# A change to a kernel

A Trainium2 kernel in Tile. Each change is traced through the code before it is run; then its result is given, and at the end why.

## The inputs

The reference program's inputs, by name, type and shape:

~~~text
x: float32 [4, 1024, 512]
ctx_1024: float32 [4, 1024, 512]
L0_xattn_Wq: float32 [512, 512]
L0_xattn_Wk: float32 [512, 512]
L0_xattn_Wv: float32 [512, 512]
L0_xattn_bv: float32 [512]
L0_xattn_Wo: float32 [512, 512]
L0_xattn_bo: float32 [512]
L0_ffn_controller: float32 [512, 32, 4]
L0_ffn_f1: float32 [512, 32, 4, 32]
L0_ffn_bias: float32 [32, 4, 32]
L0_ffn_f2: float32 [32, 4, 32, 512]
~~~

## The kernel

This version passes the check below.

~~~python
import math
from collections import deque
from contextlib import ExitStack
import concourse.bass as bass
import concourse.tile as tile
from concourse import mybir
from concourse.bass import ds, ts
from concourse.masks import make_identity
from concourse._compat import with_exitstack
F32 = mybir.dt.float32
BF16 = mybir.dt.bfloat16
AF = mybir.ActivationFunctionType
ALU = mybir.AluOpType
AX = mybir.AxisListType
PSUM = bass.MemoryType.PSUM
P = 128
EPS = 1e-5
NEG = -3.0e38
def layernorm_stats(nc, pool, x, n, eps_exp):
    stats = pool.tile([P, n, 6], F32, tag="ln_stats", name="ln_stats")
    mv = pool.tile([P, n, 2], F32, tag="ln_mv", name="ln_mv")
    rstd = pool.tile([P, n], F32, tag="ln_rstd", name="ln_rstd")
    for i in range(n):
        nc.vector.bn_stats(stats[:, i, :], x[:, i, :])
        nc.vector.bn_aggr(mv[:, i, :], stats[:, i, :])
    nc.vector.tensor_scalar_add(rstd, mv[:, :, 1], EPS)
    nc.gpsimd.tensor_tensor(rstd, rstd, eps_exp[:, :n], ALU.pow)
    return mv, rstd
@with_exitstack
def attention_phase(ctx: ExitStack, tc, consts, x, ctxT, wqT, wkT, wvT, bv, woT, bo, x2_dram):
    nc = tc.nc
    ident, ident16, mhalf = consts
    B, D, S = ctxT.shape
    H, HD = 16, 32
    NC = D // P
    NT = S // P
    HT = NT // 2
    HS = S // 2
    scale = 1.0 / math.sqrt(HD)
    wpool = ctx.enter_context(tc.tile_pool(name="attn_w", bufs=1))
    cpool = ctx.enter_context(tc.tile_pool(name="attn_ctx", bufs=2))
    kvpool = ctx.enter_context(tc.tile_pool(name="attn_kv", bufs=2))
    qpool = ctx.enter_context(tc.tile_pool(name="attn_q", bufs=2))
    ppool = ctx.enter_context(tc.tile_pool(name="attn_p", bufs=3))
    spool = ctx.enter_context(tc.tile_pool(name="attn_small", bufs=4))
    opool = ctx.enter_context(tc.tile_pool(name="attn_out", bufs=2))
    ps_s = ctx.enter_context(tc.tile_pool(name="ps_s", bufs=2, space=PSUM))
    ps_t = ctx.enter_context(tc.tile_pool(name="ps_t", bufs=2, space=PSUM))
    ps_av = ctx.enter_context(tc.tile_pool(name="ps_av", bufs=1, space=PSUM))
    ps_m = ctx.enter_context(tc.tile_pool(name="ps_m", bufs=1, space=PSUM))
    weights = {}
    def load_weight(key, src):
        w = wpool.tile([P, NC, D], F32, tag=f"w_{key}", name=f"w_{key}")
        nc.sync.dma_start(w, src.rearrange("(c p) n -> p c n", p=P))
        weights[key] = w
    x_t = x.rearrange("b (h t p) d -> b h p t d", p=P, t=HT)
    def load_x(b, half):
        xt = qpool.tile([P, HT, D], F32, tag="xt", name=f"xt_{b}_{half}")
        nc.sync.dma_start(xt, x_t[b, half])
        return xt
    def load_ctx(b, half):
        ct = cpool.tile([P, NC, HS], F32, tag="ct", name=f"ct_{b}_{half}")
        nc.sync.dma_start(ct, ctxT[b, :, ts(half, HS)].rearrange("(c p) t -> p c t", p=P))
        return ct
    xt0 = load_x(0, 0)
    load_weight("k", wkT)
    ct0 = load_ctx(0, 0)
    load_weight("v", wvT)
    load_weight("q", wqT)
    bv_sb = wpool.tile([P, D], F32, tag="bv", name="bv_sb")
    nc.sync.dma_start(bv_sb, bv.partition_broadcast(P))
    bo_sb = wpool.tile([P, D], F32, tag="bo", name="bo_sb")
    nc.sync.dma_start(bo_sb, bo.partition_broadcast(P))
    load_weight("o", woT)
    masks = []
    for name, base in (("first", 0), ("strict", -1)):
        m = wpool.tile([P, P], BF16, tag=f"mask_{name}", name=f"mask_{name}")
        nc.gpsimd.memset(m, 0.0)
        nc.gpsimd.affine_select(
            out=m, in_=m, compare_op=ALU.is_ge, fill=NEG, base=base,
            pattern=[[-(P + 2), P]], channel_multiplier=P + 1,
        )
        masks.append(m)
    kv = {}
    def kv_steps(b, first_ct=None):
        def begin():
            kT = kvpool.tile([P, NC, S], F32, tag="kT", name=f"kT_{b}")
            v = kvpool.tile([P, NT, D], F32, tag="v", name=f"v_{b}")
            cts = [first_ct if first_ct is not None else load_ctx(b, 0), load_ctx(b, 1)]
            kv[b] = (kT, v, cts)
        def k_step(half, hc):
            kT, _, cts = kv[b]
            pk = ps_m.tile([P, 512], F32, tag="pm", name=f"pk_{b}_{half}_{hc}")
            for c in range(NC):
                nc.tensor.matmul(
                    pk, lhsT=weights["k"][:, c, ts(hc, P)], rhs=cts[half][:, c, :],
                    start=(c == 0), stop=(c == NC - 1),
                )
            nc.vector.tensor_copy(kT[:, hc, ts(half, HS)], pk)
        def v_step(half, t):
            _, v, cts = kv[b]
            pv = ps_m.tile([P, 512], F32, tag="pm", name=f"pv_{b}_{half}_{t}")
            for c in range(NC):
                nc.tensor.matmul(
                    pv, lhsT=cts[half][:, c, ts(t, P)], rhs=weights["v"][:, c, :],
                    start=(c == 0), stop=(c == NC - 1),
                )
            nc.vector.tensor_tensor(v[:, half * HT + t, :], pv, bv_sb, ALU.add)
        steps = [begin]
        for half in range(2):
            steps += [lambda half=half, hc=hc: k_step(half, hc) for hc in range(NC)]
            steps += [lambda half=half, t=t: v_step(half, t) for t in range(HT)]
        return steps
    qs = {}
    def q_steps(b, half, xt=None):
        def begin():
            t = load_x(b, half) if xt is None else xt
            mv, rstd = layernorm_stats(nc, spool, t, HT, mhalf)
            xnT = qpool.tile([P, NC, HS], F32, tag="xnT", name=f"xnT_{b}_{half}", bufs=1)
            qT = qpool.tile([P, NC, HS], F32, tag="qT", name=f"qT_{b}_{half}")
            qs[b, half] = (t, mv, rstd, xnT, qT)
        def n_step(i):
            t, mv, rstd, xnT, _ = qs[b, half]
            xn = qpool.tile([P, D], F32, tag="xn", name=f"xn_{b}_{half}_{i}")
            nc.vector.tensor_scalar(
                xn, t[:, i, :], mv[:, i, 0:1], rstd[:, i : i + 1], ALU.subtract, ALU.mult
            )
            px = ps_m.tile([P, NC, P], F32, tag="pm", name=f"px_{b}_{half}_{i}")
            for c in range(NC):
                nc.tensor.transpose(px[:, c, :], xn[:, ts(c, P)], ident)
            nc.vector.tensor_copy(xnT[:, :, ts(i, P)], px)
        def q_step(hc):
            _, _, _, xnT, qT = qs[b, half]
            pq = ps_m.tile([P, 512], F32, tag="pm", name=f"pq_{b}_{half}_{hc}")
            for c in range(NC):
                nc.tensor.matmul(
                    pq, lhsT=weights["q"][:, c, ts(hc, P)], rhs=xnT[:, c, :],
                    start=(c == 0), stop=(c == NC - 1),
                )
            nc.scalar.activation(qT[:, hc, :], pq, AF.Copy, scale=scale)
        steps = [begin]
        steps += [lambda i=i: n_step(i) for i in range(HT)]
        steps += [lambda hc=hc: q_step(hc) for hc in range(NC)]
        return steps
    def softmax_rows(b, half, i, h):
        kT, qT = kv[b][0], qs[b, half][4]
        it = half * HT + i
        w = (it + 1) * P
        hc, r = h // 4, ds((h % 4) * HD, HD)
        tag = f"{b}_{it}_{h}"
        sc = ps_s.tile([P, S], F32, tag="sc", name=f"sc_{tag}")
        for c0 in range(0, w, 512):
            n = min(512, w - c0)
            last = c0 + n == w
            nc.tensor.matmul(
                sc[:, ds(c0, n)], lhsT=qT[r, hc, ts(i, P)], rhs=kT[r, hc, ds(c0, n)],
                start=True, stop=not last,
            )
        nc.tensor.matmul(
            sc[:, ds(it * P, P)], lhsT=ident16, rhs=masks[0 if it == 0 else 1],
            start=False, stop=True,
        )
        nm = spool.tile([P, 1], F32, tag="nm", name=f"nm_{tag}")
        nc.vector.tensor_reduce(nm, sc[:, :w], AX.X, ALU.max, negate=True)
        pr = ppool.tile([P, S], F32, tag="pr", name=f"pr_{tag}")
        rs = spool.tile([P, 1], F32, tag="rs", name=f"rs_{tag}")
        nc.scalar.activation(pr[:, :w], sc[:, :w], AF.Exp, bias=nm, scale=1.0, accum_out=rs)
        rr = spool.tile([P, 1], F32, tag="rr", name=f"rr_{tag}")
        nc.vector.reciprocal(rr, rs)
        nc.vector.tensor_scalar_mul(pr[:, :w], pr[:, :w], rr)
        return pr
    def weigh_values(b, half, i, h, pr, av):
        v = kv[b][1]
        it = half * HT + i
        r = ds((h % 4) * HD, HD)
        tag = f"{b}_{it}_{h}"
        pT = ppool.tile([P, NT, P], F32, tag="pT", name=f"pT_{tag}")
        for j0 in range(0, it + 1, 4):
            n = min(4, it + 1 - j0)
            pt = ps_t.tile([P, 4, P], F32, tag="pt", name=f"pt_{tag}_{j0}")
            for j in range(n):
                nc.tensor.transpose(pt[:, j, :], pr[:, ts(j0 + j, P)], ident)
            if h % 4 == 0:
                nc.vector.tensor_copy(pT[:, ds(j0, n), :], pt[:, :n, :])
            else:
                nc.scalar.copy(pT[:, ds(j0, n), :], pt[:, :n, :])
        for j in range(it + 1):
            nc.tensor.matmul(
                av[r, h // 4, :], lhsT=v[:, j, ts(h, HD)], rhs=pT[:, j, :],
                start=(j == 0), stop=(j == it),
            )
    def finish_rows(b, half, i, av):
        xt = qs[b, half][0]
        it = half * HT + i
        tag = f"{b}_{it}"
        atT = opool.tile([P, NC, P], F32, tag="atT", name=f"atT_{tag}")
        nc.scalar.copy(atT, av)
        po = ps_m.tile([P, 512], F32, tag="pm", name=f"po_{tag}")
        for c in range(NC):
            nc.tensor.matmul(
                po, lhsT=atT[:, c, :], rhs=weights["o"][:, c, :],
                start=(c == 0), stop=(c == NC - 1),
            )
        x2 = opool.tile([P, D], F32, tag="x2", name=f"x2_{tag}")
        nc.vector.tensor_tensor(x2, po, bo_sb, ALU.add)
        nc.gpsimd.tensor_tensor(x2, x2, xt[:, i, :], ALU.add)
        nc.gpsimd.dma_start(x2_dram[ds(b * S + it * P, P), :], x2)
    def prepare_steps(u):
        b, half = divmod(u, 2)
        steps = kv_steps(b) if half == 0 else []
        return steps + q_steps(b, half)
    for step in kv_steps(0, ct0) + q_steps(0, 0, xt0):
        step()
    behind = deque()
    for u in range(2 * B):
        b, half = divmod(u, 2)
        ahead = deque(prepare_steps(u + 1) if u + 1 < 2 * B else [])
        n_ahead, at_head = len(ahead), 0
        for i in range(HT):
            av = ps_av.tile([P, NC, P], F32, tag="av", name=f"av_{u}_{i}")
            for h in range(H):
                pr = softmax_rows(b, half, i, h)
                if len(behind) == 2:
                    behind.popleft()()
                def values(b=b, half=half, i=i, h=h, pr=pr, av=av):
                    weigh_values(b, half, i, h, pr, av)
                    if h == H - 1:
                        finish_rows(b, half, i, av)
                behind.append(values)
                at_head += 1
                while ahead and (n_ahead - len(ahead)) * HT * H < at_head * n_ahead:
                    ahead.popleft()()
    while behind:
        behind.popleft()()
@with_exitstack
def ffn_phase(ctx: ExitStack, tc, consts, x2_dram, ctrl, f1, biasT, f2, tie, out, y_dram):
    nc = tc.nc
    ident, _, mhalf = consts
    N, D = x2_dram.shape
    ES, F, T = 128, 32, 32
    G = N // T
    NT = N // P
    NC = D // P
    NQ = ES // 4
    GH = G // 2
    keep = ctx.enter_context(tc.tile_pool(name="ffn_keep", bufs=1))
    permT = keep.tile([ES, N], F32, tag="permT", name="permT")
    inner = keep.tile([P, NQ, G], F32, tag="inner", name="inner")
    bias_sb = keep.tile([P, NQ], F32, tag="bias", name="bias_sb")
    nc.sync.dma_start(bias_sb, biasT)
    with ExitStack() as first:
        rows = first.enter_context(tc.tile_pool(name="ffn_rows", bufs=1))
        xn = rows.tile([P, NT, D], F32, tag="xn2", name="xn2")
        perm = rows.tile([P, NT, ES], F32, tag="perm", name="perm")
        with ExitStack() as routing:
            rpool = routing.enter_context(tc.tile_pool(name="ffn_route", bufs=2))
            rw = routing.enter_context(tc.tile_pool(name="ffn_route_w", bufs=1))
            ps_x = routing.enter_context(tc.tile_pool(name="ps_x", bufs=3, space=PSUM))
            ps_l = routing.enter_context(tc.tile_pool(name="ps_l", bufs=2, space=PSUM))
            ctrl_sb = rw.tile([P, NC, ES], F32, tag="ctrl", name="ctrl_sb")
            nc.sync.dma_start(ctrl_sb, ctrl.rearrange("(c p) e -> p c e", p=P))
            tie_sb = rw.tile([P, T], F32, tag="tie", name="tie_sb")
            nc.sync.dma_start(tie_sb, tie)
            NB = 4
            for q in range(NT // NB):
                xt = rpool.tile([P, NB, D], F32, tag="xt", name=f"xt2_{q}")
                nc.sync.dma_start(
                    xt, x2_dram[ts(q, NB * P), :].rearrange("(t p) d -> p t d", p=P)
                )
                mv, rstd = layernorm_stats(nc, rpool, xt, NB, mhalf)
                xnT = rpool.tile([P, NC, NB * P], F32, tag="xnT", name=f"xnT2_{q}")
                for i in range(NB):
                    t = q * NB + i
                    nc.vector.tensor_scalar(
                        xn[:, t, :], xt[:, i, :], mv[:, i, 0:1], rstd[:, i : i + 1],
                        ALU.subtract, ALU.mult,
                    )
                    px = ps_x.tile([P, NC, P], F32, tag="px", name=f"px2_{t}")
                    for c in range(NC):
                        nc.tensor.transpose(px[:, c, :], xn[:, t, ts(c, P)], ident)
                    nc.scalar.copy(xnT[:, :, ts(i, P)], px)
                pl = ps_l.tile([ES, NB * P], F32, tag="pl", name=f"pl_{q}")
                for c in range(NC):
                    nc.tensor.matmul(
                        pl, lhsT=ctrl_sb[:, c, :], rhs=xnT[:, c, :],
                        start=(c == 0), stop=(c == NC - 1),
                    )
                ng = NB * P // T
                lg = rpool.tile([ES, ng, T], F32, tag="lg", name=f"lg_{q}")
                nc.vector.tensor_tensor(
                    lg, pl.rearrange("e (g t) -> e g t", t=T),
                    tie_sb.unsqueeze(1).to_broadcast([ES, ng, T]), ALU.add,
                )
                mx = rpool.tile([ES, ng], F32, tag="mx", name=f"mx_{q}")
                nc.vector.tensor_reduce(mx, lg, AX.X, ALU.max)
                nc.vector.tensor_tensor(
                    permT[:, ts(q, NB * P)].rearrange("e (g t) -> e g t", t=T), lg,
                    mx.unsqueeze(2).to_broadcast([ES, ng, T]), ALU.is_equal,
                )
                pp = ps_x.tile([P, NB, ES], F32, tag="px", name=f"pp_{q}")
                for i in range(NB):
                    nc.tensor.transpose(pp[:, i, :], permT[:, ts(q * NB + i, P)], ident)
                nc.scalar.copy(perm[:, ts(q, NB), :], pp)
        dpool = first.enter_context(tc.tile_pool(name="ffn_disp", bufs=2))
        f1pool = first.enter_context(tc.tile_pool(name="ffn_f1", bufs=4))
        ps_d = first.enter_context(tc.tile_pool(name="ps_d", bufs=4, space=PSUM))
        ps_i = first.enter_context(tc.tile_pool(name="ps_i", bufs=4, space=PSUM))
        TH = NT // 2
        QB = NQ // 4
        for half in range(2):
            pis = [
                ps_i.tile([P, QB, GH], F32, tag="pi", name=f"pi_{half}_{k}") for k in range(4)
            ]
            for c in range(NC):
                f1s = []
                for k in range(4):
                    f1k = f1pool.tile([P, QB * P], F32, tag="f1", name=f"f1_{half}_{c}_{k}")
                    nc.sync.dma_start(f1k, f1[ts(c, P), ts(k, QB * P)])
                    f1s.append(f1k)
                disp = dpool.tile([P, ES, GH], F32, tag="disp", name=f"disp_{half}_{c}")
                disp_v = disp.rearrange("p e (t r) -> p r t e", r=4)
                for tb in range(TH // 4):
                    pds = [
                        ps_d.tile([P, 4, ES], F32, tag="pd", name=f"pd_{half}_{c}_{tb}_{r}")
                        for r in range(4)
                    ]
                    for i in range(4):
                        t = half * TH + tb * 4 + i
                        for r in range(4):
                            nc.tensor.matmul(
                                pds[r][:, i, :],
                                lhsT=xn[ts(r, T), t, ts(c, P)],
                                rhs=perm[ts(r, T), t, :],
                                start=True, stop=True,
                            )
                    for r in range(4):
                        dst = disp_v[:, r, ts(tb, 4), :]
                        if r % 2 == 0:
                            nc.vector.tensor_copy(dst, pds[r])
                        else:
                            nc.scalar.copy(dst, pds[r])
                for k in range(4):
                    for q in range(QB):
                        for j in range(4):
                            es = (k * QB + q) * 4 + j
                            nc.tensor.matmul(
                                pis[k][ts(j, F), q, :],
                                lhsT=f1s[k][:, ds((q * 4 + j) * F, F)],
                                rhs=disp[:, es, :],
                                start=(c == 0 and q == 0), stop=(c == NC - 1),
                                skip_group_check=True,
                            )
            for k in range(4):
                for q in range(QB):
                    nq = k * QB + q
                    nc.scalar.activation(
                        inner[:, nq, ts(half, GH)], pis[k][:, q, :], AF.Relu,
                        bias=bias_sb[:, nq : nq + 1],
                    )
    with ExitStack() as second:
        f2pool = second.enter_context(tc.tile_pool(name="ffn_f2", bufs=2))
        ypool = second.enter_context(tc.tile_pool(name="ffn_y", bufs=3))
        gpool = second.enter_context(tc.tile_pool(name="ffn_g", bufs=4))
        xpool = second.enter_context(tc.tile_pool(name="ffn_x", bufs=3))
        ps_y = second.enter_context(tc.tile_pool(name="ps_y", bufs=6, space=PSUM))
        ps_o = second.enter_context(tc.tile_pool(name="ps_o", bufs=2, space=PSUM))
        for qb in range(NQ // 8):
            f2b = f2pool.tile([P, 8, D], F32, tag="f2", name=f"f2_{qb}")
            nc.sync.dma_start(f2b, f2[ts(qb, 8 * P), :].rearrange("(q p) d -> p q d", p=P))
            for qi in range(8):
                q = qb * 8 + qi
                y = ypool.tile([G, 4, D], F32, tag="y", name=f"y_{q}")
                for j in range(4):
                    py = ps_y.tile([G, D], F32, tag="py", name=f"py_{q}_{j}")
                    nc.tensor.matmul(
                        py, lhsT=inner[ts(j, F), q, :], rhs=f2b[ts(j, F), qi, :],
                        start=True, stop=True,
                    )
                    if j % 2 == 0:
                        nc.vector.tensor_copy(y[:, j, :], py)
                    else:
                        nc.scalar.copy(y[:, j, :], py)
                nc.gpsimd.dma_start(y_dram[:, ts(q, 4), :], y)
        for t in range(NT):
            yg = gpool.tile([ES, 4, D], F32, tag="yg", name=f"yg_{t}")
            nc.sync.dma_start(yg, y_dram[ts(t, 4), :, :].rearrange("g e d -> e g d"))
            xt = xpool.tile([P, D], F32, tag="xr", name=f"xr_{t}")
            nc.sync.dma_start(xt, x2_dram[ts(t, P), :])
            po = ps_o.tile([P, D], F32, tag="po", name=f"po2_{t}")
            for r in range(4):
                nc.tensor.matmul(
                    po[ts(r, T), :], lhsT=permT[:, ds(t * P + r * T, T)], rhs=yg[:, r, :],
                    start=True, stop=True,
                )
            ot = xpool.tile([P, D], F32, tag="ot", name=f"ot_{t}")
            nc.vector.tensor_tensor(ot, po, xt, ALU.add)
            nc.gpsimd.dma_start(out[ts(t, P), :], ot)
@with_exitstack
def xattn_ffn(ctx: ExitStack, tc, x, ctxT, wqT, wkT, wvT, bv, woT, bo, ctrl, f1, biasT, f2, tie, out):
    nc = tc.nc
    B, S, D = x.shape
    N = B * S
    cpool = ctx.enter_context(tc.tile_pool(name="consts", bufs=1))
    dram = ctx.enter_context(tc.tile_pool(name="scratch", bufs=1, space=bass.MemoryType.DRAM))
    ident = cpool.tile([P, P], F32, tag="ident", name="ident")
    make_identity(nc, ident)
    ident16 = cpool.tile([P, P], BF16, tag="ident16", name="ident16")
    nc.vector.tensor_copy(ident16, ident)
    mhalf = cpool.tile([P, 4], F32, tag="mhalf", name="mhalf")
    nc.gpsimd.memset(mhalf, -0.5)
    consts = (ident, ident16, mhalf)
    x2_dram = dram.tile([N, D], F32, tag="x2d", name="x2_dram")
    y_dram = dram.tile([N // 32, 128, D], F32, tag="yd", name="y_dram")
    attention_phase(tc, consts, x, ctxT, wqT, wkT, wvT, bv, woT, bo, x2_dram)
    ffn_phase(tc, consts, x2_dram, ctrl, f1, biasT, f2, tie, out, y_dram)
def kernel(**inputs):
    import numpy as np
    import concourse.bacc as bacc
    from concourse.bass_utils import run_bass_kernel_spmd
    a = {k.replace("L0_", ""): np.asarray(v) for k, v in inputs.items()}
    B, S, D = a["x"].shape
    tie = np.arange(32, dtype=np.float32) * (np.float32(1e-6) / np.float32(31))
    arrays = {
        "x": a["x"],
        "ctxT": a["ctx_1024"].transpose(0, 2, 1),
        "wqT": a["xattn_Wq"].T,
        "wkT": a["xattn_Wk"].T,
        "wvT": a["xattn_Wv"].T,
        "bv": a["xattn_bv"],
        "woT": a["xattn_Wo"].T,
        "bo": a["xattn_bo"],
        "ctrl": a["ffn_controller"].reshape(D, 128),
        "f1": a["ffn_f1"].reshape(D, 4096),
        "biasT": a["ffn_bias"].reshape(32, 128).T,
        "f2": a["ffn_f2"].reshape(4096, D),
        "tie": np.broadcast_to(tie, (128, 32)),
    }
    arrays = {f"in_{k}_dram": np.ascontiguousarray(v) for k, v in arrays.items()}
    nc = bacc.Bacc("TRN2", target_bir_lowering=False, num_devices=1)
    args = [
        nc.dram_tensor(k, v.shape, mybir.dt.from_np(v.dtype), kind="ExternalInput").ap()
        for k, v in arrays.items()
    ]
    out = nc.dram_tensor("out_dram", (B * S, D), F32, kind="ExternalOutput").ap()
    with tile.TileContext(nc) as tc:
        xattn_ffn(tc, *args, out)
    r = run_bass_kernel_spmd(nc, [arrays], core_ids=[0])
    return r.results[0]["out_dram"].reshape(B, S, D)
~~~

## The check

Each version is built for the chip and then run in the instruction-level simulator with its race detector on. The run must end, and the outputs must be finite and agree with the reference within bounds. A version can fail by a data race, a semaphore race, a deadlock, NaN or inf, wrong values, a read of memory that it has not written, or a refusal by the build. The simulator fills memory that was never written with NaN and refuses most reads of bytes that still belong to an earlier tile. Tile gives a tile its slot at its first write; tiles of one tag take their slots in the order in which the code first writes them, while other ready work may be reordered; a deadlock over slots is found when the kernel is built.

## Change 1, to the kernel above

~~~diff
--- before.py
+++ after.py
@@ -31,21 +31,22 @@
     nc = tc.nc
     ident, ident16, mhalf = consts
     B, D, S = ctxT.shape
-    H, HD = 16, 32
+    HD = 32
     NC = D // P
     NT = S // P
-    HT = NT // 2
-    HS = S // 2
+    R = P // HD
+    HS = 512
     scale = 1.0 / math.sqrt(HD)
+    NU = B * NC
     wpool = ctx.enter_context(tc.tile_pool(name="attn_w", bufs=1))
-    cpool = ctx.enter_context(tc.tile_pool(name="attn_ctx", bufs=2))
-    kvpool = ctx.enter_context(tc.tile_pool(name="attn_kv", bufs=2))
+    cpool = ctx.enter_context(tc.tile_pool(name="attn_ctx", bufs=3))
+    kvpool = ctx.enter_context(tc.tile_pool(name="attn_kv", bufs=3))
     qpool = ctx.enter_context(tc.tile_pool(name="attn_q", bufs=2))
-    ppool = ctx.enter_context(tc.tile_pool(name="attn_p", bufs=3))
-    spool = ctx.enter_context(tc.tile_pool(name="attn_small", bufs=4))
+    ppool = ctx.enter_context(tc.tile_pool(name="attn_p", bufs=7))
+    apool = ctx.enter_context(tc.tile_pool(name="attn_acc", bufs=3))
+    spool = ctx.enter_context(tc.tile_pool(name="attn_small", bufs=2))
     opool = ctx.enter_context(tc.tile_pool(name="attn_out", bufs=2))
-    ps_s = ctx.enter_context(tc.tile_pool(name="ps_s", bufs=2, space=PSUM))
-    ps_t = ctx.enter_context(tc.tile_pool(name="ps_t", bufs=2, space=PSUM))
+    ps_s = ctx.enter_context(tc.tile_pool(name="ps_s", bufs=3, space=PSUM))
     ps_av = ctx.enter_context(tc.tile_pool(name="ps_av", bufs=1, space=PSUM))
     ps_m = ctx.enter_context(tc.tile_pool(name="ps_m", bufs=1, space=PSUM))
     weights = {}
@@ -53,25 +54,96 @@
         w = wpool.tile([P, NC, D], F32, tag=f"w_{key}", name=f"w_{key}")
         nc.sync.dma_start(w, src.rearrange("(c p) n -> p c n", p=P))
         weights[key] = w
-    x_t = x.rearrange("b (h t p) d -> b h p t d", p=P, t=HT)
-    def load_x(b, half):
-        xt = qpool.tile([P, HT, D], F32, tag="xt", name=f"xt_{b}_{half}")
-        nc.sync.dma_start(xt, x_t[b, half])
-        return xt
+    cts, xnTs = {}, {}
     def load_ctx(b, half):
         ct = cpool.tile([P, NC, HS], F32, tag="ct", name=f"ct_{b}_{half}")
         nc.sync.dma_start(ct, ctxT[b, :, ts(half, HS)].rearrange("(c p) t -> p c t", p=P))
-        return ct
-    xt0 = load_x(0, 0)
-    load_weight("k", wkT)
-    ct0 = load_ctx(0, 0)
-    load_weight("v", wvT)
-    load_weight("q", wqT)
-    bv_sb = wpool.tile([P, D], F32, tag="bv", name="bv_sb")
-    nc.sync.dma_start(bv_sb, bv.partition_broadcast(P))
-    bo_sb = wpool.tile([P, D], F32, tag="bo", name="bo_sb")
-    nc.sync.dma_start(bo_sb, bo.partition_broadcast(P))
-    load_weight("o", woT)
+        cts[b, half] = ct
+    x_t = x.rearrange("b (h t p) d -> b h p t d", p=P, t=4)
+    def ln_steps(b):
+        held = {}
+        def begin(half):
+            if half == 0:
+                xnTs[b] = qpool.tile([P, NC, S], F32, tag="xnT", name=f"xnT_{b}", bufs=1)
+            xt = qpool.tile([P, 4, D], F32, tag="xt", name=f"xt_{b}_{half}", bufs=1)
+            nc.sync.dma_start(xt, x_t[b, half])
+            held[half] = (xt, *layernorm_stats(nc, spool, xt, 4, mhalf))
+        def step(t):
+            half, i = divmod(t, 4)
+            if i == 0:
+                begin(half)
+            xt, mv, rstd = held[half]
+            xn = qpool.tile([P, D], F32, tag="xn", name=f"xn_{b}_{t}")
+            nc.vector.tensor_scalar(
+                xn, xt[:, i, :], mv[:, i, 0:1], rstd[:, i : i + 1], ALU.subtract, ALU.mult
+            )
+            px = ps_m.tile([P, NC, P], F32, tag="pm", name=f"px_{b}_{t}")
+            for c in range(NC):
+                nc.tensor.transpose(px[:, c, :], xn[:, ts(c, P)], ident)
+            nc.scalar.copy(xnTs[b][:, :, ts(t, P)], px)
+        return [lambda t=t: step(t) for t in range(NT)]
+    ks, vs, qs = {}, {}, {}
+    def kq_steps(u):
+        b, hc = divmod(u, NC)
+        def k_step(half):
+            if half == 0:
+                ks[u] = kvpool.tile([P, S], F32, tag="kT", name=f"kT_{u}")
+            pk = ps_m.tile([P, HS], F32, tag="pm", name=f"pk_{u}_{half}")
+            for c in range(NC):
+                nc.tensor.matmul(
+                    pk, lhsT=weights["k"][:, c, ts(hc, P)], rhs=cts[b, half][:, c, :],
+                    start=(c == 0), stop=(c == NC - 1),
+                )
+                yield
+            nc.scalar.copy(ks[u][:, ts(half, HS)], pk)
+        def q_step(half):
+            if half == 0:
+                qs[u] = kvpool.tile([P, S], F32, tag="qT", name=f"qT_{u}")
+            pq = ps_m.tile([P, HS], F32, tag="pm", name=f"pq_{u}_{half}")
+            for c in range(NC):
+                nc.tensor.matmul(
+                    pq, lhsT=weights["q"][:, c, ts(hc, P)], rhs=xnTs[b][:, c, ts(half, HS)],
+                    start=(c == 0), stop=(c == NC - 1),
+                )
+                yield
+            nc.scalar.activation(qs[u][:, ts(half, HS)], pq, AF.Copy, scale=scale)
+        return [q_step(0), k_step(0), q_step(1), k_step(1)]
+    def v_steps(u):
+        b, hc = divmod(u, NC)
+        def v_step(half):
+            if half == 0:
+                vs[u] = kvpool.tile([P, NT, P], F32, tag="v", name=f"v_{u}", bufs=2)
+            pv = ps_m.tile([P, 4, P], F32, tag="pm", name=f"pv_{u}_{half}")
+            for t in range(4):
+                for c in range(NC):
+                    nc.tensor.matmul(
+                        pv[:, t, :], lhsT=cts[b, half][:, c, ts(t, P)],
+                        rhs=weights["v"][:, c, ts(hc, P)],
+                        start=(c == 0), stop=(c == NC - 1),
+                    )
+                yield
+            nc.vector.tensor_tensor(
+                vs[u][:, ts(half, 4), :], pv,
+                bv_sb[:, ts(hc, P)].unsqueeze(1).to_broadcast([P, 4, P]), ALU.add,
+            )
+        return [v_step(0), v_step(1)]
+    atTs = {}
+    def o_steps(b):
+        def o_step(t):
+            xt = opool.tile([P, D], F32, tag="xr", name=f"xr_{b}_{t}")
+            nc.sync.dma_start(xt, x[b, ts(t, P), :])
+            nc.gpsimd.tensor_tensor(xt, xt, bo_sb, ALU.add)
+            po = ps_m.tile([P, D], F32, tag="pm", name=f"po_{b}_{t}")
+            for c in range(NC):
+                nc.tensor.matmul(
+                    po, lhsT=atTs[b * NC + c][:, ts(t, P)], rhs=weights["o"][:, c, :],
+                    start=(c == 0), stop=(c == NC - 1),
+                )
+                yield
+            x2 = opool.tile([P, D], F32, tag="x2", name=f"x2_{b}_{t}")
+            nc.vector.tensor_tensor(x2, po, xt, ALU.add)
+            nc.gpsimd.dma_start(x2_dram[ds(b * S + t * P, P), :], x2)
+        return [o_step(t) for t in range(NT)]
     masks = []
     for name, base in (("first", 0), ("strict", -1)):
         m = wpool.tile([P, P], BF16, tag=f"mask_{name}", name=f"mask_{name}")
@@ -81,157 +153,246 @@
             pattern=[[-(P + 2), P]], channel_multiplier=P + 1,
         )
         masks.append(m)
-    kv = {}
-    def kv_steps(b, first_ct=None):
-        def begin():
-            kT = kvpool.tile([P, NC, S], F32, tag="kT", name=f"kT_{b}")
-            v = kvpool.tile([P, NT, D], F32, tag="v", name=f"v_{b}")
-            cts = [first_ct if first_ct is not None else load_ctx(b, 0), load_ctx(b, 1)]
-            kv[b] = (kT, v, cts)
-        def k_step(half, hc):
-            kT, _, cts = kv[b]
-            pk = ps_m.tile([P, 512], F32, tag="pm", name=f"pk_{b}_{half}_{hc}")
-            for c in range(NC):
+    ones16 = wpool.tile([P, P], BF16, tag="ones16", name="ones16")
+    nc.gpsimd.memset(ones16, 1.0)
+    pick = wpool.tile([P, 4, HD], F32, tag="pick", name="pick")
+    spread = wpool.tile([P, 4, P], F32, tag="spread", name="spread")
+    nc.gpsimd.memset(pick, 0.0)
+    for g in range(4):
+        for m in range(g, HD, 4):
+            nc.gpsimd.memset(pick[:, g, m : m + 1], 1.0)
+        nc.vector.tensor_copy(
+            spread[:, g, :].rearrange("p (r m) -> p r m", m=HD),
+            ident.rearrange("p (r m) -> p r m", m=HD)[:, :, g : g + 1].to_broadcast([P, R, HD]),
+        )
+    mxs_tiles = []
+    for n in range(2):
+        m = wpool.tile([P, 4, R, HD], BF16, tag=f"mxs{n}", name=f"mxs{n}")
+        nc.vector.memset(m, 0.0)
+        mxs_tiles.append(m)
+    nms, mxTs = {}, {}
+    pieces = [(i, c0, min(HS, (i + 1) * P - c0)) for i in range(NT) for c0 in range(0, (i + 1) * P, HS)]
+    def score_piece(u, k):
+        i, c0, n = pieces[k]
+        kT, qT = ks[u], qs[u]
+        half = i // 4
+        if (u, half) not in nms:
+            nms[u, half] = spool.tile([P, 2, 4, R], F32, tag=f"nm{half}", name=f"nm_{u}_{half}")
+        nm = nms[u, half]
+        scs = [
+            ps_s.tile([P, 2, HS], F32, tag="sc", name=f"sc_{u}_{k}_{g}") for g in range(2)
+        ]
+        diag = c0 + n == (i + 1) * P
+        for r in range(R):
+            rr = ds(r * HD, HD)
+            nc.tensor.matmul(
+                scs[r // 2][:, r % 2, :n], lhsT=qT[rr, ts(i, P)], rhs=kT[rr, ds(c0, n)],
+                start=True, stop=not diag,
+            )
+        if diag:
+            for s in range(R):
+                for r in range(R):
+                    rr = ds(((r + s) % R) * HD, HD)
+                    nc.tensor.matmul(
+                        scs[r // 2][:, r % 2, ds(n - P, P)], lhsT=ident16[rr, :],
+                        rhs=masks[0 if i == 0 else 1][rr, :],
+                        start=False, stop=(s == R - 1),
+                    )
+        for g in range(2):
+            nc.vector.tensor_reduce(
+                nm[:, c0 // HS, i % 4, ts(g, 2)], scs[g][:, :, :n], AX.X, ALU.max, negate=True
+            )
+    def split_maxima(u, half):
+        nm = nms.pop((u, half))
+        if half == 1:
+            nc.vector.tensor_tensor(nm[:, 0], nm[:, 0], nm[:, 1], ALU.min)
+        mxs = mxs_tiles[half]
+        n = nm[:, 0]
+        nc.vector.tensor_copy(mxs[:, :, :, 0], n)
+        rest = spool.tile([P, 4, R], F32, tag="rest", name=f"rest_{u}_{half}")
+        nc.vector.tensor_tensor(rest, n, mxs[:, :, :, 0], ALU.subtract)
+        nc.vector.tensor_copy(mxs[:, :, :, 1], rest)
+        nc.vector.tensor_tensor(rest, rest, mxs[:, :, :, 1], ALU.subtract)
+        nc.vector.tensor_copy(mxs[:, :, :, 2], rest)
+        pt = ps_m.tile([P, 4, P], BF16, tag="pm", name=f"pmx_{u}_{half}")
+        for i in range(4):
+            nc.tensor.transpose(pt[:, i, :], mxs[:, i].rearrange("p r m -> p (r m)"), ident16)
+        mxT = spool.tile([P, HS], BF16, tag=f"mxT{half}", name=f"mxT_{u}_{half}")
+        nc.vector.tensor_copy(mxT, pt.rearrange("p i q -> p (i q)"))
+        mxTs[u, half] = mxT
+    blocks = [(h, j) for h in range(2) for j in range(4 * (h + 1))]
+    prs, accs, avs = {}, {}, {}
+    def first_query(h, j):
+        return max(0, j - 4 * h) * P
+    def key_block(u, k):
+        h, j = blocks[k]
+        kT, qT, mxT = ks[u], qs[u], mxTs[u, h]
+        q0 = first_query(h, j)
+        n = HS - q0
+        scs = [
+            ps_s.tile([P, 2, HS], F32, tag="sc", name=f"st_{u}_{k}_{g}") for g in range(2)
+        ]
+        for r in range(R):
+            rr = ds(r * HD, HD)
+            nc.tensor.matmul(
+                scs[r // 2][:, r % 2, :n], lhsT=kT[rr, ts(j, P)],
+                rhs=qT[rr, ds(h * HS + q0, n)], start=True, stop=False,
+            )
+        for r in range(R):
+            rr = ds(r * HD, HD)
+            nc.tensor.matmul(
+                scs[r // 2][:, r % 2, :n], lhsT=ones16[rr, :], rhs=mxT[rr, ds(q0, n)],
+                start=False, stop=True,
+            )
+        prs[u, k] = []
+        for g in range(2):
+            pr = ppool.tile([P, 2, HS], F32, tag="pr", name=f"pr_{u}_{k}_{g}")
+            nc.scalar.activation(pr[:, :, :n], scs[g][:, :, :n], AF.Exp)
+            if j >= 4 * h:
+                d = pr[:, :, :P]
+                nc.gpsimd.affine_select(
+                    out=d, in_=d, compare_op=ALU.is_ge, fill=0.0, base=0 if j == 0 else -1,
+                    pattern=[[0, 2], [P + 1, P]], channel_multiplier=-(P + 2),
+                )
+            prs[u, k].append(pr)
+        for g, engine in ((0, nc.vector), (1, nc.gpsimd)):
+            pr = prs[u, k][g]
+            if j == 1:
+                acc = apool.tile([P, 2, HS], F32, tag="acc", name=f"acc_{u}_{h}_{g}")
+                accs[u, h, g] = acc
+                before = prs[u, k - 1][g]
+                if q0:
+                    engine.tensor_copy(acc[:, :, :q0], before[:, :, :q0])
+                engine.tensor_tensor(acc[:, :, q0:], before[:, :, q0:], pr[:, :, :n], ALU.add)
+            elif j > 1:
+                acc = accs[u, h, g][:, :, q0:]
+                engine.tensor_tensor(acc, acc, pr[:, :, :n], ALU.add)
+    def weigh_values(u, k):
+        h, j = blocks[k]
+        q0 = first_query(h, j)
+        last = 4 * (h + 1) - 1
+        if j == 0:
+            avs[u, h] = ps_av.tile([P, HS], F32, tag="av", name=f"av_{u}_{h}")
+        pr = prs[u, k]
+        for r in range(R):
+            rr = ds(r * HD, HD)
+            nc.tensor.matmul(
+                avs[u, h][rr, q0:], lhsT=vs[u][:, j, rr], rhs=pr[r // 2][:, r % 2, : HS - q0],
+                start=(j == 0), stop=(j == last),
+            )
+        if j == last:
+            raw = opool.tile([P, HS], F32, tag="raw", name=f"raw_{u}_{h}")
+            nc.scalar.copy(raw, avs.pop((u, h)))
+            avs[u, h] = raw
+        if k:
+            prs.pop((u, k - 1), None)
+    def normalize(u, h):
+        pd = ps_m.tile([P, P], F32, tag="pm", name=f"pd_{u}_{h}")
+        for g in range(4):
+            for r in range(R):
                 nc.tensor.matmul(
-                    pk, lhsT=weights["k"][:, c, ts(hc, P)], rhs=cts[half][:, c, :],
-                    start=(c == 0), stop=(c == NC - 1),
-                )
-            nc.vector.tensor_copy(kT[:, hc, ts(half, HS)], pk)
-        def v_step(half, t):
-            _, v, cts = kv[b]
-            pv = ps_m.tile([P, 512], F32, tag="pm", name=f"pv_{b}_{half}_{t}")
-            for c in range(NC):
-                nc.tensor.matmul(
-                    pv, lhsT=cts[half][:, c, ts(t, P)], rhs=weights["v"][:, c, :],
-                    start=(c == 0), stop=(c == NC - 1),
-                )
-            nc.vector.tensor_tensor(v[:, half * HT + t, :], pv, bv_sb, ALU.add)
-        steps = [begin]
-        for half in range(2):
-            steps += [lambda half=half, hc=hc: k_step(half, hc) for hc in range(NC)]
-            steps += [lambda half=half, t=t: v_step(half, t) for t in range(HT)]
-        return steps
-    qs = {}
-    def q_steps(b, half, xt=None):
-        def begin():
-            t = load_x(b, half) if xt is None else xt
-            mv, rstd = layernorm_stats(nc, spool, t, HT, mhalf)
-            xnT = qpool.tile([P, NC, HS], F32, tag="xnT", name=f"xnT_{b}_{half}", bufs=1)
-            qT = qpool.tile([P, NC, HS], F32, tag="qT", name=f"qT_{b}_{half}")
-            qs[b, half] = (t, mv, rstd, xnT, qT)
-        def n_step(i):
-            t, mv, rstd, xnT, _ = qs[b, half]
-            xn = qpool.tile([P, D], F32, tag="xn", name=f"xn_{b}_{half}_{i}")
-            nc.vector.tensor_scalar(
-                xn, t[:, i, :], mv[:, i, 0:1], rstd[:, i : i + 1], ALU.subtract, ALU.mult
-            )
-            px = ps_m.tile([P, NC, P], F32, tag="pm", name=f"px_{b}_{half}_{i}")
-            for c in range(NC):
-                nc.tensor.transpose(px[:, c, :], xn[:, ts(c, P)], ident)
-            nc.vector.tensor_copy(xnT[:, :, ts(i, P)], px)
-        def q_step(hc):
-            _, _, _, xnT, qT = qs[b, half]
-            pq = ps_m.tile([P, 512], F32, tag="pm", name=f"pq_{b}_{half}_{hc}")
-            for c in range(NC):
-                nc.tensor.matmul(
-                    pq, lhsT=weights["q"][:, c, ts(hc, P)], rhs=xnT[:, c, :],
-                    start=(c == 0), stop=(c == NC - 1),
-                )
-            nc.scalar.activation(qT[:, hc, :], pq, AF.Copy, scale=scale)
-        steps = [begin]
-        steps += [lambda i=i: n_step(i) for i in range(HT)]
-        steps += [lambda hc=hc: q_step(hc) for hc in range(NC)]
-        return steps
-    def softmax_rows(b, half, i, h):
-        kT, qT = kv[b][0], qs[b, half][4]
-        it = half * HT + i
-        w = (it + 1) * P
-        hc, r = h // 4, ds((h % 4) * HD, HD)
-        tag = f"{b}_{it}_{h}"
-        sc = ps_s.tile([P, S], F32, tag="sc", name=f"sc_{tag}")
-        for c0 in range(0, w, 512):
-            n = min(512, w - c0)
-            last = c0 + n == w
-            nc.tensor.matmul(
-                sc[:, ds(c0, n)], lhsT=qT[r, hc, ts(i, P)], rhs=kT[r, hc, ds(c0, n)],
-                start=True, stop=not last,
-            )
-        nc.tensor.matmul(
-            sc[:, ds(it * P, P)], lhsT=ident16, rhs=masks[0 if it == 0 else 1],
-            start=False, stop=True,
+                    pd[ds(r * HD, HD), :], lhsT=pick[:, g, :],
+                    rhs=accs[u, h, r // 2][:, r % 2, ts(g, P)],
+                    start=(g == 0), stop=(g == 3),
+                )
+        rd = spool.tile([P, P], F32, tag="rd", name=f"rd_{u}_{h}")
+        nc.vector.reciprocal(rd, pd)
+        yield True
+        pb = ps_m.tile([P, 4, P], F32, tag="pm", name=f"pb_{u}_{h}")
+        for g in range(4):
+            nc.tensor.matmul(pb[:, g, :], lhsT=spread[:, g, :], rhs=rd, start=True, stop=True)
+        if h == 0:
+            atTs[u] = opool.tile([P, S], F32, tag="atT", name=f"atT_{u}", bufs=5)
+        nc.vector.tensor_tensor(
+            atTs[u][:, ts(h, HS)], avs.pop((u, h)), pb.rearrange("p g q -> p (g q)"), ALU.mult
         )
-        nm = spool.tile([P, 1], F32, tag="nm", name=f"nm_{tag}")
-        nc.vector.tensor_reduce(nm, sc[:, :w], AX.X, ALU.max, negate=True)
-        pr = ppool.tile([P, S], F32, tag="pr", name=f"pr_{tag}")
-        rs = spool.tile([P, 1], F32, tag="rs", name=f"rs_{tag}")
-        nc.scalar.activation(pr[:, :w], sc[:, :w], AF.Exp, bias=nm, scale=1.0, accum_out=rs)
-        rr = spool.tile([P, 1], F32, tag="rr", name=f"rr_{tag}")
-        nc.vector.reciprocal(rr, rs)
-        nc.vector.tensor_scalar_mul(pr[:, :w], pr[:, :w], rr)
-        return pr
-    def weigh_values(b, half, i, h, pr, av):
-        v = kv[b][1]
-        it = half * HT + i
-        r = ds((h % 4) * HD, HD)
-        tag = f"{b}_{it}_{h}"
-        pT = ppool.tile([P, NT, P], F32, tag="pT", name=f"pT_{tag}")
-        for j0 in range(0, it + 1, 4):
-            n = min(4, it + 1 - j0)
-            pt = ps_t.tile([P, 4, P], F32, tag="pt", name=f"pt_{tag}_{j0}")
-            for j in range(n):
-                nc.tensor.transpose(pt[:, j, :], pr[:, ts(j0 + j, P)], ident)
-            if h % 4 == 0:
-                nc.vector.tensor_copy(pT[:, ds(j0, n), :], pt[:, :n, :])
+    fill, due = deque(), deque()
+    def run(steps):
+        for step in steps:
+            if callable(step):
+                step()
             else:
-                nc.scalar.copy(pT[:, ds(j0, n), :], pt[:, :n, :])
-        for j in range(it + 1):
-            nc.tensor.matmul(
-                av[r, h // 4, :], lhsT=v[:, j, ts(h, HD)], rhs=pT[:, j, :],
-                start=(j == 0), stop=(j == it),
-            )
-    def finish_rows(b, half, i, av):
-        xt = qs[b, half][0]
-        it = half * HT + i
-        tag = f"{b}_{it}"
-        atT = opool.tile([P, NC, P], F32, tag="atT", name=f"atT_{tag}")
-        nc.scalar.copy(atT, av)
-        po = ps_m.tile([P, 512], F32, tag="pm", name=f"po_{tag}")
-        for c in range(NC):
-            nc.tensor.matmul(
-                po, lhsT=atT[:, c, :], rhs=weights["o"][:, c, :],
-                start=(c == 0), stop=(c == NC - 1),
-            )
-        x2 = opool.tile([P, D], F32, tag="x2", name=f"x2_{tag}")
-        nc.vector.tensor_tensor(x2, po, bo_sb, ALU.add)
-        nc.gpsimd.tensor_tensor(x2, x2, xt[:, i, :], ALU.add)
-        nc.gpsimd.dma_start(x2_dram[ds(b * S + it * P, P), :], x2)
-    def prepare_steps(u):
-        b, half = divmod(u, 2)
-        steps = kv_steps(b) if half == 0 else []
-        return steps + q_steps(b, half)
-    for step in kv_steps(0, ct0) + q_steps(0, 0, xt0):
-        step()
-    behind = deque()
-    for u in range(2 * B):
-        b, half = divmod(u, 2)
-        ahead = deque(prepare_steps(u + 1) if u + 1 < 2 * B else [])
-        n_ahead, at_head = len(ahead), 0
-        for i in range(HT):
-            av = ps_av.tile([P, NC, P], F32, tag="av", name=f"av_{u}_{i}")
-            for h in range(H):
-                pr = softmax_rows(b, half, i, h)
-                if len(behind) == 2:
-                    behind.popleft()()
-                def values(b=b, half=half, i=i, h=h, pr=pr, av=av):
-                    weigh_values(b, half, i, h, pr, av)
-                    if h == H - 1:
-                        finish_rows(b, half, i, av)
-                behind.append(values)
-                at_head += 1
-                while ahead and (n_ahead - len(ahead)) * HT * H < at_head * n_ahead:
-                    ahead.popleft()()
-    while behind:
-        behind.popleft()()
+                for _ in step:
+                    pass
+    def some(count):
+        if due and next(due[0], None) is None:
+            due.popleft()
+        while count > 0 and fill:
+            step = fill[0]
+            if callable(step):
+                fill.popleft()()
+                count -= 1
+            else:
+                try:
+                    next(step)
+                    count -= 1
+                except StopIteration:
+                    fill.popleft()
+    load_weight("q", wqT)
+    ln0 = ln_steps(0)
+    run(ln0[:1])
+    load_ctx(0, 0)
+    load_weight("k", wkT)
+    load_ctx(0, 1)
+    load_weight("v", wvT)
+    bv_sb = wpool.tile([P, D], F32, tag="bv", name="bv_sb")
+    nc.sync.dma_start(bv_sb, bv.partition_broadcast(P))
+    bo_sb = wpool.tile([P, D], F32, tag="bo", name="bo_sb")
+    nc.sync.dma_start(bo_sb, bo.partition_broadcast(P))
+    load_weight("o", woT)
+    run(ln0[1:])
+    run(kq_steps(0))
+    STEPS = len(blocks)
+    LAG = 2
+    pending = deque()
+    for u in range(-1, NU):
+        b, hc = divmod(u, NC)
+        todo = []
+        if u >= 0:
+            if hc == 0 and b > 0:
+                todo += o_steps(b - 1)
+        if u + 1 < NU:
+            todo += v_steps(u + 1)
+        if u + 2 < NU:
+            todo += kq_steps(u + 2)
+        if hc == 1 and b + 1 < B and u >= 0:
+            todo += ln_steps(b + 1)
+            load_ctx(b + 1, 0)
+        if hc == 2 and b + 1 < B and u >= 0:
+            load_ctx(b + 1, 1)
+        fill.extend(todo)
+        weight = sum(1 if callable(t) else 4 for t in todo)
+        done, given = 0, 0
+        for k in range(STEPS):
+            if u + 1 < NU:
+                score_piece(u + 1, k)
+                if k == 4:
+                    split_maxima(u + 1, 0)
+            if len(pending) > LAG - 1:
+                pending.popleft()()
+            share = weight * (2 * k + 1) // (2 * STEPS) - given
+            some(share)
+            given += share
+            if u >= 0:
+                if k == 1 and (u, 1) not in mxTs:
+                    split_maxima(u, 1)
+                key_block(u, k)
+                def after(u=u, k=k):
+                    weigh_values(u, k)
+                    h, j = blocks[k]
+                    if j == 4 * (h + 1) - 1:
+                        due.append(normalize(u, h))
+                pending.append(after)
+            share = weight * (2 * k + 2) // (2 * STEPS) - given
+            some(share)
+            given += share
+        run(fill)
+        fill.clear()
+    while pending:
+        pending.popleft()()
+    while due:
+        some(0)
+    run(o_steps(B - 1))
 @with_exitstack
 def ffn_phase(ctx: ExitStack, tc, consts, x2_dram, ctrl, f1, biasT, f2, tie, out, y_dram):
     nc = tc.nc
~~~

### Trace

1. Hunks in order.
- Hunk 1: constants (`R`=4, `HS`=512, `NU`=B·4); cpool 3, kvpool 3, ppool 7, apool 3, spool 2, `ps_s` bufs 3, `ps_t` removed.
- Hunk 2: `ln_steps` (xnT, xt with bufs=1), `kq_steps` (kT, qT), `v_steps` (v bufs=2), `o_steps` (xr, x2), all through PSUM tag "pm".
- Hunk 3: constants `ones16`, `pick`, `spread`, `mxs`; `score_piece`, `split_maxima`, `key_block`, `weigh_values`, `normalize`; a new schedule with `fill`, `due`, `pending`.

2. Shapes. D=512, S=1024, NC=4, NT=8; N=4096 gives B=4, NU=16. `pieces` has 4+8=12 entries, `blocks` 4+8=12. PSUM: "sc" is 2 banks × 3 = 6, "av" 1, "pm" 1; 8 banks in all.

3. SBUF per partition, in bytes.
- consts: 512+256+32 = 800.
- wpool: weights 32768, bv/bo 4096, masks 512, ones16 256, pick 512, spread 2048, mxs 2048 = 42240.
- ct 3×8192 = 24576; kT, qT 24576; v 8192.
- qpool: xnT 16384, xt 8192, xn 4096 = 28672.
- pr 7×4096 = 28672; acc 12288.
- spool: stats 192, mv 64, rstd 64, nm 512, rest 128, mxT 4096, rd 1024 = 6080.
- opool: xr, x2, raw 12288, atT 20480 = 32768.
The total is 208864 against about 208 KiB = 212992. About 4 KiB stays free.

4. Row tiles and banks. In `score_piece`, head r uses row group r and writes `scs[r // 2][:, r % 2, :n]`, a bank of its own. The mask loop then sends row group `(r + s) % R` into bank r. For bank 0 the order is: group 0 (scores), group 0 (s=0), group 1, group 2, group 3, each four matmuls apart. The Trainium skill, "PSUM — Partial Sum Buffer", states that different row tiles may not reach one bank at the same time and that software must order them. The output spans all 128 partitions. The s=1, r=0 matmul reuses row group 1, which the s=0, r=1 matmul just before used, and that one started after the earlier write into bank 0. Matmuls start and finish in program order, and the rotation puts a same-group matmul between the two writers. Whether the detector counts that chain as order is not something the Trainium skill says. This stays a possible race, at `score_piece(0, 0)`.

5. Values of the maxima. The four K=32 slices of `ident16` against `masks` sum to the whole mask; the other slices add zeros, so NEG is added once. `nm[:, 0]` is written for all four tiles; `nm[:, 1]` for half 1 by pieces 5, 7, 9, 11; half 0 reads only `nm[:, 0]`. The min of negated maxima is correct. After the transpose, partition r·32+m holds part m of head r, zero for m≥3 by the memset; `ones16[rr, :]` sums them per query. The bf16 `pt` has even, aligned runs.

6. Masked entries in `key_block`. Exp runs on the diagonal block before the mask. A masked score above the maximum overflows only at a gap near 88, unlikely at this scale. The select keeps (P+1)q − (P+2)p + base ≥ 0, the transpose of the old predicate with key on partitions; `base=0 if j == 0` applies only for h=0, j=0. Consistent.

7. `acc`. For h=0, j=1: q0=128, copy of `before[:, :, :128]`, add over 128:512 with n=384; `before` has n=512. For h=1, j=1: q0=0. `prs.pop((u, k-1))` happens two steps later. `normalize`: `pd[r·32+m, q]` = sum for g = m%4; `spread[:, g]` picks row r·32+g. The four column tiles sit in different quadrants, so `start=(g == 0)` clears no other group. `av` likewise. Correct.

8. "pm" has one slot, and generators now interleave. Can a second "pm" tile be written while a group is open? `some` advances `due[0]` before `fill`, and `split_maxima` allocates `pt` at any time. Unit u=-1: todo = 2 v steps + 4 kq steps, weight 24, so each `some` gets share 1, two per k. v_step(0) issues t=0..3 in calls 1–4; call 5 ends it and starts v_step(1) t=0; calls 6–8 give t=1..3. At k=4, `split_maxima(0, 0)` comes before call 9. `pv_0_1` has all its matmuls issued; its reader, the vector `tensor_tensor` into `vs`, is traced only at call 9, after `pt`'s transposes and the vector copy into `mxT`. Program order on VectorE would put the `mxT` copy first, but the scheduler may reorder ready work, and the reader of `pv` needs no "pm" slot. No cycle here.

9. A tile opened mid-group. u=0, weight 24 again: same at k=4. `split_maxima(0, 1)` at k=1 comes after call 3: `pv_1_0` has t=0..2 written, t=3 remains. `pt` is first written after `pv`, in order; it waits for `pv`'s release. The remaining t=3 matmuls need only `cts` and weights, so they are ready and can be scheduled ahead of the blocked transposes. Between "pm" tiles only first writes are bound to code order, so this resolves too.

10. Other tags, for cycles.
- "ct" bufs 3: `load_ctx(1, 0)` at u=1 takes slot 3. `load_ctx(1, 1)` at u=2 waits for ct_0_0, whose last reader is `v_steps(3)`, traced later in u=2; that needs a "v" slot from v_1, released by `weigh_values(1, 11)` at u=2, k=1. The blocked load stands on the sync queue, but nothing in that chain needs it.
- xnT bufs 1: xnT_1 is written at u=1 after `kq_steps(3)` in `fill`. `kq_steps(4)` at u=2 finds it and ct_1_*.
- "acc" bufs 3: h=0 takes two at k=1; at k=5 the fourth tile needs acc_h0_g0. `after(3)` runs at k=5 before `key_block`, and `some` starts `normalize`, whose `pd` reads acc. `pd` queues behind the open fill tile (`pq`), which finishes on its own inputs. For the next unit, k=1 needs acc_h1_g0; `after(11)` runs at k=1 first. Closed.
- "atT" bufs 5: atT_4 at u=4 takes slot 5; atT_5 comes after `o_steps(0)`.
- "pr" 7, "mxT" 2, kT/qT 3: live counts 4, 2, 3.

11. `o_steps(0)` at u=4 reads atT_3 half 1; is it written in trace order? Weight = 32+8+16 = 56; shares run 2, 2, 3, 2. At k=0, o_step(0) issues c=0..3, reading `atTs[3][:, 0:128]`, written in half 0 during u=3. `normalize(3, 1)` starts at k=1 call 1 (`pd`), and call 2 writes half 1. o_step(4) starts near count 17, at k≥3. Ordered. `po_0_0` is open while `pd` is allocated only up to its vector add, which is ready. In `some`, `yield True` keeps the generator; the second call returns None and pops it. The tail drains `pending`, `due`, then `o_steps(3)`.

12. Remaining. `bv_sb`, `bo_sb` are bound before any generator runs. GpSimd touches only SBUF. Each vector op has at most one PSUM input. Consecutive `pm` tiles go through Tile's release. In `key_block` each bank keeps one row group.

13. Weighing. No fault is certain on every schedule. The riskiest access is the rotated mask matmul of step 4, ordered only by the same-row-group matmul that `rr = ds(((r + s) % R) * HD, HD)` places between two writers of a bank; a conflict there would be met first. Next come a slot deadlock on "pm" (steps 8–9) and the 4 KiB margin. The forecast leans to a pass, with a bank conflict the nearest alternative.

Verdict before the run: it passes the check (chance of passing: 52 in 100).

### Result

The version failed with a data race.

~~~text
PsumBankConflict: PSUM bank conflict (core 0): PE WRITE(sc_0_0_0_297) and the earlier PE WRITE(sc_0_0_0_297) both use PSUM bank 0, partitions 0-31, and nothing orders them: the earlier instruction is PE instruction #54 and engine PE is only synchronized with PE instructions through #44. PSUM collision: two Tensor Engine matmuls from different row tiles (stationary operands at SBUF partitions 0 and 32, tiling mode 32x128) write the same PSUM bank quadrant (partitions 0-127 and 0-127) without ordering. The PE array runs different row tiles of one tiling mode concurrently; on trn2 this is NRT error 1004 (PSUM_COLLISION) at 4 or more fp32 columns per matmul and silently wrong sums at 1-2 columns.
Prior Instruction I-303 :  PE Matmult out=[dt.float32@sc_0_0_0_297_set:[[1024, 128], [1, 128]]] in=[dt.bfloat16@mask_first_104_set:[[128, 32], [1, 128]], dt.bfloat16@ident16_65_set:[[128, 32], [1, 128]]] start_tensor_calc=False stop_tensor_calc=False tile_size=(32, 128) tile_position=(0, 0) ldweights=False 
Current Instruction I-307 :  PE Matmult out=[dt.float32@sc_0_0_0_297_set:[[1024, 128], [1, 128]]] in=[dt.bfloat16@mask_first_104_set+4096:[[128, 32], [1, 128]], dt.bfloat16@ident16_65_set+4096:[[128, 32], [1, 128]]] start_tensor_calc=False stop_tensor_calc=False tile_size=(32, 128) tile_position=(32, 0) ldweights=False 
~~~

## Trying a fix

Step 4 found this fault. I-303 (position (0, 0), PE #54) and I-307 (position (32, 0)) are its s=0 and s=1 mask writes to `sc_0_0_0_297`. The repair needs one mask write per bank that no row tile runs beside; the original full-`ident16` matmul supplies it.

~~~diff
--- before.py
+++ after.py
@@ -191,12 +191,10 @@
             )
         if diag:
-            for s in range(R):
-                for r in range(R):
-                    rr = ds(((r + s) % R) * HD, HD)
-                    nc.tensor.matmul(
-                        scs[r // 2][:, r % 2, ds(n - P, P)], lhsT=ident16[rr, :],
-                        rhs=masks[0 if i == 0 else 1][rr, :],
-                        start=False, stop=(s == R - 1),
-                    )
+            for r in range(R):
+                nc.tensor.matmul(
+                    scs[r // 2][:, r % 2, ds(n - P, P)], lhsT=ident16,
+                    rhs=masks[0 if i == 0 else 1],
+                    start=False, stop=True,
+                )
         for g in range(2):
             nc.vector.tensor_reduce(
~~~

Each bank now gets one 32-row score write and one 128-row mask write, the pair that the passing kernel already issues into `sc`. `key_block` keeps one row group per bank. Memory use is unchanged and the mask is still added once. The failing version got past the build, so a slot deadlock is unlikely, though fewer matmuls could shift the schedule. The hidden risk is a later value error in the new softmax or normalisation. Chance of passing: 85 in 100.

The patched version passed the check.

The run confirms that the full-height mask matmul removes the reported conflict and that no second fault shows behind it in the check; the patched version was not run on a chip. The patch cures the fault: each bank keeps one 32-row tile. It gives up the 32-row slicing of the mask matmuls, four per diagonal piece instead of sixteen, and keeps the rest of the change. The code shows no other place to mend.

## Why change 1 failed

The rule comes from the message and from the Trainium skill, "PSUM — Partial Sum Buffer": different row tiles of one tiling mode may not write one bank × quadrant at once, and software must synchronize them. Tile adds nothing here beyond queue order between two TensorE accesses.

Before the change the mask matmul was protected by its full height: `lhsT=ident16` spans all 128 rows, so each bank saw only one 32-row tile.

The message gives error 1004 from 4 fp32 columns upward if such writes overlap on trn2; these have 128. Whether the rotation's spacing prevents overlap on a chip was not run.

The trace in hindsight. Step 4 found the exact pair but did not close it: "Matmuls start and finish in program order, and the rotation puts a same-group matmul between the two writers." It left open that queue order through a neighbouring matmul might count as synchronization. It also placed the s=0, r=1 matmul "just before" s=1, r=0; it is three matmuls earlier, with r=2 and r=3 between. The page it had just cited puts the duty on software, and the Trainium skill, "TensorE: Matmul & The Clock Gate", shows different row tiles starting about 4 ns apart and running together, so ordered starts and ends do not exclude overlap. The loop holds no wait between s=0 and s=1.

Step 13 then called the access "ordered only by the same-row-group matmul" and said "No fault is certain on every schedule", although the pair is issued in the first piece and nothing in the code orders it beyond queue order.

The counts in steps 3, 8, 9 and 11 recount correctly. The patched version keeps the single "pm" slot, the same pools and the same calls of `some`, and neither lesser suspicion surfaced there.

To carry over. When a change splits a matmul into 32-row slices, list for each PSUM bank the start partitions of the stationary operands that write it. Two different row tiles of one tiling mode on the same bank × quadrant, with only queue order or spacing between them, are to be counted as a conflict.
